# A change to a kernel

A Trainium2 kernel in raw Bass. Each change is traced through the code before it is run; then its result is given, and at the end why.

## The inputs

From the reference program:

~~~python
kernel_name = 'mk_adj_ffn_d1_adj_r2_63d396'
~~~

The reference program's inputs, by name, type and shape:

~~~text
x: float32 [8, 1024, 128]
adj: int32 [8, 1024, 1024]
L0_gnn_W: float32 [256, 128]
L0_gnn_b: float32 [128]
L0_ffn_route_id: int32 [64]
L0_ffn_Wi: float32 [256, 128]
L0_ffn_bi: float32 [256]
L0_ffn_Wr: float32 [2, 16, 256, 256]
L0_ffn_br: float32 [2, 16, 256]
L0_ffn_Ws: float32 [2, 1, 256, 256]
L0_ffn_bs: float32 [2, 1, 256]
L0_ffn_Wo: float32 [128, 256]
L0_ffn_bo: float32 [128]
~~~

## The kernel

This version passes the check below. Parts that the changes do not touch are left out, as marked.

~~~python
from contextlib import ExitStack
import concourse.bass as bass
from concourse import mybir
F32 = mybir.dt.float32
BF16 = mybir.dt.bfloat16
I32 = mybir.dt.int32
ALU = mybir.AluOpType
ACT = mybir.ActivationFunctionType
AX_X = mybir.AxisListType.X
P = 128
TOPK = 25
ROUNDS = 4
EPS = 1e-5
NEG_BIG = -3.0e38
HUBS = 2
SPLITS = 3
CHUNKS = 2
AHEAD = 3
RING = 4
HALF = 13
GROUPS = [(0, 1), (1, 1), (2, 2), (4, 2), (6, 2)]
CAPS = [[9, 8, 7, 7, 7, 7],
# ... lines 23 to 26 left out
def slot_order():
    def of(many):
        return [(g, r, sum(c >= r for c in CAPS[g])) for g in range(len(GROUPS)) if GROUPS[g][1] == many
                for r in range(1, CAPS[g][0] + 1)]
    two, one = of(2), of(1)
    order = two[:len(two) - len(one)]
    for a, b in zip(two[len(two) - len(one):], one):
        order += [a, b]
    return order
SLOTS = slot_order()
NS = len(SLOTS)
def gnn_ffn_program(nc, x, adj, gnn_W, gnn_b, route_id, Wi, bi, Wr, br, Ws, bs, Wo, bo, out):
    B, N, C = x.shape
    IT = N // P
    T = B * IT
    TT = IT - HUBS
    COLS = TT * P
    CW = COLS // CHUNKS
    HID = Wi.shape[0]
    HC = HID // P
    L, NE = Wr.shape[0], Wr.shape[1]
    E1 = NE + 1
    NB = L * NE + L + 1
    NG = len(GROUPS)
    BANK = 512
    SMALL = 7 + 2 * SPLITS
    TABROW = N + P
    WROW = HC * HID + HC
    ZROWS = 16
    ZEROS = -(-B * TABROW // (P * ZROWS))
    NW = L * E1
    CAP_RUNS = [(g, t, t + n, CAPS[g][t]) for g in range(NG) for t in range(TT)
                for n in [sum(c == CAPS[g][t] for c in CAPS[g][t:])] if t == 0 or CAPS[g][t] != CAPS[g][t - 1]]
    CONSTS = NG + 9
    assert HC == 2 and L == 2 and all(w == TT for _, _, w in SLOTS[0:2])
    ORDER = [2, 3, 4, 5, 6, 7, 0, 1]
    TR_AT = {3: 0, 4: 1, 5: 2, 6: 3, 7: 4, 8: 5}
    PICK_AT = {9: (0, 0), 10: (0, 1), 11: (1, 0), 12: (1, 1)}
    MOST_AT = {11: 0, 13: 1}
    RANK_AT = {14 + jt: jt for jt in range(IT)}
    TOP_AT = [9, 10, 11, 13, 14, 15, 16, 18, 19, 20, 21, 23, 24, 25, 26, 27]
    REDUCE_AT = {5: (0, 0), 12: (0, 1), 17: (1, 0), 22: (1, 1)}
    W_AT = {12: [(0, 0), (0, 1)], 13: [(1, 0), (1, 1)]}
    LAYER_AT = [{14 + i: i for i in range(IT)}, {22 + i: i for i in range(IT)}]
    OUT_AT = {30: 0, 31: 1}
    WEIGHTS_AT = [4 + m if m < 6 else NS + m - 6 for m in range(NW)]
# ... lines 73 to 77 left out
    table = nc.dram_tensor("feature_table", [B * TABROW, C], F32, kind="Internal").ap()
    table_b = table.rearrange("(b r) c -> b r c", b=B)
    folded = nc.dram_tensor("folded_weights", [L * E1, P, WROW], F32, kind="Internal").ap()
    wr_t = Wr.rearrange("l e (j p) d -> (l e) p j d", p=P)
    ws_t = Ws.rearrange("l s (j p) d -> (l s) p j d", p=P)
    with ExitStack() as ctx:
        def sb(name, shape, dt=F32):
            return ctx.enter_context(nc.sbuf_tensor(name, shape, dt))
        def pb(name, shape, dt=F32):
            return ctx.enter_context(nc.psum_tensor(name, shape, dt))
        def sem(name):
            return ctx.enter_context(nc.semaphore(name))
        ident = sb("ident", [P, P])
        identb = sb("identb", [P, P], BF16)
        before = sb("before", [P, P], BF16)
        onesb = sb("onesb", [P, P], BF16)
        pick = sb("pick", [P, IT, NG + 1], BF16)
        down = sb("down", [P, N])
        ranks = sb("ranks", [P, 32])
        base = sb("base", [P, B])
        lane = sb("lane", [P, 1])
        spread = sb("spread", [P, TOPK])
        caps = sb("caps", [NG + 1, B, TT])
        gw = sb("gw", [P, 2, C])
        bias_rows = sb("bias_rows", [SPLITS, 2, BANK // C, C], BF16)
        wiT = sb("wiT", [P, HID])
        woT = sb("woT", [P, HC, C])
        biasT = sb("biasT", [P, HC, NB])
        bias = sb("bias", [P, E1, L, HC])
# ... lines 107 to 119 left out
        adj_sb = sb("adj_sb", [P, 4, N], I32)
        mask = sb("mask", [P, 2, N], BF16)
        at = sb("at", [P, IT, COLS], BF16)
        rank = sb("rank", [P, 2, IT, COLS], BF16)
        onehot = sb("onehot", [P, RING, 2, COLS], BF16)
        acc = sb("acc", [P, 2, COLS])
        aggT = sb("aggT", [P, COLS])
        most = sb("most", [NG + 1, B * TT])
        overb = sb("overb", [NG + 1, B * TT], BF16)
        over = sb("over", [1, B * TT], I32)
        over_any = sb("over_any", [1, 1], I32)
        score = sb("score", [P, HUBS, N])
        top = sb("top", [P, HUBS, 8 * ROUNDS])
        idx = sb("idx", [P, 2, HUBS, TOPK], I32)
        floor = sb("floor", [P, 2, HUBS])
# ... lines 135 to 154 left out
        NIN = 4
        NST = 4
# ... lines 157 to 163 left out
        prep_f = [p[:, :].bitcast(F32) for p in prep_ps]
        s_memset = sem("s_memset")
        s_const = sem("s_const")
# ... lines 167 to 185 left out
        s_tab = [sem(f"s_tab{i}") for i in range(2)]
        s_adj = [sem(f"s_adj{i}") for i in range(4)]
        s_scored = sem("s_scored")
        s_mask = sem("s_mask")
        s_tr = sem("s_tr")
        s_at = sem("s_at")
        s_cnt = sem("s_cnt")
        s_most = sem("s_most")
        s_rank = sem("s_rank")
        s_q = sem("s_q")
        s_onehot = sem("s_onehot")
        s_slot = sem("s_slot")
        s_max = sem("s_max")
        s_agg = sem("s_agg")
# ... lines 200 to 221 left out
        s_overb = sem("s_overb")
        s_overs = sem("s_overs")
        s_over = sem("s_over")
# ... lines 225 to 247 left out
        def positions():
            for s in range(B + 2):
                for p in range(NS):
                    yield s, p
        def weights_at(s, p, late):
            at_ = s * NS + p - late
            return [m for m in range(NW) if WEIGHTS_AT[m] == at_]
        def matrix(m):
            return (m, NE) if m < L else ((m - L) // NE, (m - L) % NE)
# ... lines 257 to 272 left out
        def _(sp):
            def load_x(b):
                sp.dma_start(xs[:, b % 3, :, :], x_t[b]).then_inc(s_x[b % 3], 16)
            def load_adj(b, q):
                sp.dma_start(adj_sb[:, q % 4, :], adj_t[b * IT + ORDER[q]]).then_inc(s_adj[q % 4], 16)
            def load_w(m):
                sp.dma_start(w_in[m % NIN], ws_t[m] if m < L else wr_t[m - L]).then_inc(s_wload[m % NIN], 16)
# ... lines 280 to 297 left out
            for s, p in positions():
                k = s - 2
                if p == 0 and 0 <= k < B:
                    if k == 0:
                        sp.wait_ge(s_route, 1)
                        for i in range(NST):
                            sp.wait_ge(s_wstore[i], 16 * len(range(i, NW, NST)))
                    for i in range(IT):
                        e = sp.value_load(route[0:1, k * IT + i:k * IT + i + 1], min_val=0, max_val=NE)
                        if k > 0:
                            sp.wait_ge(s_r[1], (k - 1) * IT + i + 1)
                        sp.dma_start(wst[:, i, :], folded[bass.ds(e, 1)].rearrange("a p w -> (a p) w")
                                     ).then_inc(s_w[i], 16)
                if s < B:
                    if 3 <= p < 5:
                        sp.wait_ge(s_mask, s * TT + p - 2)
                        load_adj(s, p + 1)
                    if 5 <= p < 7:
                        sp.wait_ge(s_mask, s * TT + p - 2)
                        load_adj(s, p + 1)
                    if p == 11 and s + 1 < B:
                        sp.wait_ge(s_mask, s * TT + TT)
                        load_adj(s + 1, 0)
                        load_adj(s + 1, 1)
                        if s >= 2:
                            sp.wait_ge(s_var2, s - 1)
# ... lines 324 to 351 left out
            def tile_again(t, b, one, dma):
                sp.dma_start(adj_sb[:, 0, :], adj_t[bass.ds(t, 1)].rearrange("a p n -> (a p) n")).then_inc(r_adj, 16)
                sp.dma_start(xs[:, 0, 0, :], x_rows[bass.ds(t, 1)].rearrange("a p c -> (a p) c")).then_inc(r_x, 16)
                e = sp.value_load(route[0:1, bass.ds(t, 1)], min_val=0, max_val=NE)
                for l in range(L):
                    sp.dma_start(wst[:, l, :], folded[bass.ds(e + l * E1, 1)].rearrange("a p w -> (a p) w")
                                 ).then_inc(r_w[l], 16)
                sp.wait_ge(s_const, CONSTS)
                sp.wait_ge(r_y, one)
                sp.dma_start(out_rows[bass.ds(t, 1)].rearrange("a p c -> (a p) c"), y[:, 0, :]).then_inc(r_stored, 16)
                sp.wait_ge(s_const, CONSTS)
                sp.wait_ge(r_stored, dma)
            again(sp, tile_again)
        @block.gpsimd
        def _(pool):
            pool.memset(ident[:, :], 0.0).then_inc(s_memset, 1)
            pool.memset(onesb[:, :], 1.0).then_inc(s_memset, 1)
            pool.memset(pick[:, :, :], 0.0).then_inc(s_memset, 1)
            pool.wait_ge(s_memset, 3)
            pool.affine_select(out=ident[:, :], in_=ident[:, :], compare_op=ALU.not_equal, fill=1.0,
                               base=0, pattern=[[-1, P]], channel_multiplier=1).then_inc(s_memset, 1)
            pool.affine_select(out=before[:, :], in_=onesb[:, :], compare_op=ALU.is_gt, fill=0.0,
                               base=0, pattern=[[1, P]], channel_multiplier=-1).then_inc(s_memset, 1)
            pool.wait_ge(s_memset, 5)
            pool.affine_select(out=before[:, :], in_=before[:, :], compare_op=ALU.not_equal, fill=256.0,
                               base=0, pattern=[[1, P]], channel_multiplier=-1).then_inc(s_const, 1)
            pool.tensor_copy(identb[:, :], ident[:, :]).then_inc(s_const, 1)
            for g, (first, many) in enumerate(GROUPS):
                pool.memset(pick[:, first:first + many, g:g + 1], 1.0).then_inc(s_const, 1)
            pool.memset(pick[:, :, NG:NG + 1], 1.0).then_inc(s_const, 1)
            pool.iota(down[:, :], [[-1, N]], N, channel_multiplier=0,
                      allow_small_or_imprecise_dtypes=True).then_inc(s_const, 1)
            pool.iota(ranks[:, :], [[1, 32]], 1, channel_multiplier=0,
                      allow_small_or_imprecise_dtypes=True).then_inc(s_const, 1)
            pool.iota(base[:, :], [[TABROW, B]], N, channel_multiplier=0,
                      allow_small_or_imprecise_dtypes=True).then_inc(s_const, 1)
            pool.iota(lane[:, :], [[1, 1]], 0, channel_multiplier=1,
                      allow_small_or_imprecise_dtypes=True).then_inc(s_const, 1)
            pool.memset(gath[:, 0:ZROWS, :], 0.0).then_inc(s_const, 1)
            pool.memset(caps[:, :, :], float(TOPK)).then_inc(s_const, 1)
            pool.wait_ge(s_const, CONSTS)
            for q in range(4):
                pool.wait_ge(s_adj[q], 16)
            for z in range(0, B * TABROW, P * ZROWS):
                rows = min(ZROWS, (B * TABROW - z) // P)
                pool.dma_start(table[z:z + P * rows].rearrange("(p t) c -> p t c", p=P), gath[:, 0:rows, :]
                               ).then_inc(s_zero, 16)
            for g, t0, t1, cap in CAP_RUNS:
                pool.affine_select(out=caps[:, :, t0:t1], in_=caps[:, :, t0:t1], compare_op=ALU.not_equal,
                                   fill=float(cap), base=-g, pattern=[[0, B], [0, t1 - t0]], channel_multiplier=1)
                pool.drain()
            pool.wait_ge(s_zero, 16 * ZEROS)
            def first_rest(b):
                pool.wait_ge(s_hi, b + 1)
                pool.tensor_tensor(rest[:, :, :], xn[:, b % 3, :, :], xsplit[:, b % 2, 0],
                                   ALU.subtract).then_inc(s_rest, 1)
            def second_rest(b):
                pool.wait_ge(s_mid, b + 1)
                pool.tensor_tensor(xsplit[:, b % 2, 2], rest[:, :, :], xsplit[:, b % 2, 1],
                                   ALU.subtract).then_inc(s_split, 1)
            def gather(b, h, entries, signal, reduced):
                pool.wait_ge(s_idx, b * HUBS + h + 1)
                if b + h > 0:
                    pool.wait_ge(reduced, b * HUBS + h)
                pool.wait_ge(s_tab[b % 2], 16 * (b // 2 + 1))
                for j in entries:
                    pool.indirect_dma_start(gath[:, j, :], None, table,
                                            bass.IndirectOffsetOnAxis(ap=idx[:, b % 2, h, j:j + 1], axis=0)
                                            ).then_inc(signal, 16)
# ... lines 421 to 429 left out
            def tile_again(t, b, one, dma):
                pool.wait_ge(s_const, CONSTS)
                pool.wait_ge(r_idx, one)
                for j in range(TOPK):
                    pool.indirect_dma_start(gath[:, j, :], None, table,
                                            bass.IndirectOffsetOnAxis(ap=idx[:, 0, 0, j:j + 1], axis=0)
                                            ).then_inc(r_gath, 16)
            again(pool, tile_again)
        @block.scalar
        def _(act):
            act.wait_ge(s_const, CONSTS)
            def normalise(to, source, t):
                return act.activation(to, source, ACT.Identity, bias=shift1[:, t], scale=rstd1[:, t])
            def finish(k, p):
                if p == 0:
                    for g in range(2):
                        act.wait_ge(s_nT, 3 * k + g + 1)
                        act.activation(xnT[:, 4 * g:4 * g + 4, :].rearrange("p t c -> p (t c)"),
                                       ffn_ps[1 - g][:, :], ACT.Copy).then_inc(s_nTc, 1)
                if p == 1:
                    act.wait_ge(s_nT, 3 * k + 3)
                    act.activation(hubT[:, :, :].rearrange("p t c -> p (t c)"), ffn_ps[1][:, 0:HUBS * C],
                                   ACT.Copy).then_inc(s_nTc, 1)
                if p == 7:
                    act.wait_ge(s_var2, k + 1)
                    act.activation(std2[:, :], mv2[:, :, 1], ACT.Sqrt).then_inc(s_std2, 1)
                if p in (8, 9):
                    g = p - 8
                    if k > 0:
                        act.wait_ge(s_out[g], 16 * k)
                    act.wait_ge(s_norm2, k + 1)
                    for i in range(4 * g, 4 * g + 4):
                        ins = act.activation(h0[:, i, :], x1[:, i, :], ACT.Identity, bias=shift2[:, i:i + 1],
                                             scale=r2[:, i:i + 1])
                    ins.then_inc(s_h0, 1)
                if p in (10, 11):
                    g = p - 10
                    act.wait_ge(s_h0T, 2 * k + g + 1)
                    act.activation(h0T[:, 4 * g:4 * g + 4, :].rearrange("p t c -> p (t c)"),
                                   ffn_ps[1 - g][:, :], ACT.Copy).then_inc(s_h0c, 1)
                for g, j in W_AT.get(p, []):
                    act.wait_ge(s_in, 4 * k + 2 * g + j + 1)
                    act.activation(hT[:, 0, j, 4 * g:4 * g + 4, :].rearrange("p t c -> p (t c)"),
                                   ffn_ps[1 - j][:, :], ACT.Relu, bias=biasT[:, j, NB - 1:NB]).then_inc(s_inr, 1)
                for l in range(L):
                    if p in LAYER_AT[l]:
                        i = LAYER_AT[l][p]
                        act.wait_ge(s_l[l], k * IT + i + 1)
                        for j in range(HC):
                            ins = act.activation(hT[:, 1 - l, j, i, :], ffn_ps[(i + 1) % 2][:, j * P:(j + 1) * P],
                                                 ACT.Relu, bias=wst[:, i, HC * HID + j:HC * HID + j + 1])
                        ins.then_inc(s_r[l], 1)
            def prepare(s, p):
                if p in TR_AT:
                    n = TR_AT[p]
                    act.wait_ge(s_tr, s * TT + n + 1)
                    act.activation(at[:, :, n * P:(n + 1) * P],
                                   prep_ps[n % 2][:, :].rearrange("p (j i) -> p j i", j=IT),
                                   ACT.Square).then_inc(s_at, 1)
                if p in RANK_AT:
                    jt = RANK_AT[p]
                    for c in range(CHUNKS):
                        act.wait_ge(s_rank, 2 * IT * s + 2 * jt + c + 1)
                        if jt == 0 and c == 0 and s >= 2:
                            act.wait_ge(s_agg, s - 1)
# ... lines 495 to 499 left out
                if 9 <= p < 13:
# ... lines 501 to 509 left out
                    if p == 12:
                        ins.then_inc(s_xn, 1)
                if p == 13:
                    act.wait_ge(s_xn, s + 1)
# ... lines 514 to 518 left out
                    act.activation(xsplit[:, s % 2, 1], rest[:, :, :], ACT.Copy).then_inc(s_mid, 1)
            for s, p in positions():
                for m in weights_at(s, p, 2):
                    l, e = matrix(m)
                    act.wait_ge(s_wfold, m + 1)
                    act.dma_start(folded[l * E1 + e], wst[:, m % NST, :]).then_inc(s_wstore[m % NST], 16)
                if s < B and 2 <= p < 2 + TT:
                    n = p - 2
                    q = ORDER.index(n + HUBS)
                    act.wait_ge(s_adj[q % 4], 32 * s + 16 * (q // 4 + 1))
                    if n >= 2 or s > 0:
                        act.wait_ge(s_tr, s * TT + n - 1)
                    act.activation(mask[:, n % 2, :], adj_sb[:, q % 4, :], ACT.Sign).then_inc(s_mask, 1)
                if 2 <= s:
                    finish(s - 2, p)
                if s < B:
                    prepare(s, p)
            def tile_again(t, b, one, dma):
                one_tile = bass.ds(t, 1)
                act.wait_ge(s_const, CONSTS)
                act.wait_ge(r_x, dma)
                normalise(rest[:, 0, :], xs[:, 0, 0, :], one_tile).then_inc(r_xn, 1)
                act.wait_ge(s_const, CONSTS)
                act.wait_ge(r_T, one)
                act.activation(xnT[:, 0, :], ffn_ps[0][:, 0:C], ACT.Copy)
                act.activation(hubT[:, 0, :], ffn_ps[1][:, 0:C], ACT.Copy).then_inc(r_Tc, 1)
                act.wait_ge(s_const, CONSTS)
                act.wait_ge(r_var, one)
                act.activation(std2[:, 0:1], mv2[:, 0, 1:2], ACT.Sqrt).then_inc(r_std, 1)
                act.wait_ge(s_const, CONSTS)
                act.wait_ge(r_h0T, one)
                act.activation(h0T[:, 0, :], ffn_ps[1][:, 0:C], ACT.Copy).then_inc(r_h0c, 1)
                act.wait_ge(s_const, CONSTS)
                act.wait_ge(r_in, one)
                for j in range(HC):
                    ins = act.activation(hT[:, 0, j, 0, :], slot_ps[0][:, j * P:(j + 1) * P], ACT.Relu,
                                         bias=biasT[:, j, NB - 1:NB])
                ins.then_inc(r_inr, 1)
                for l in range(L):
                    act.wait_ge(s_const, CONSTS)
                    act.wait_ge(r_l[l], one)
                    for j in range(HC):
                        ins = act.activation(hT[:, 1 - l, j, 0, :], ffn_ps[l][:, j * P:(j + 1) * P], ACT.Relu,
                                             bias=wst[:, l, HC * HID + j:HC * HID + j + 1])
                    ins.then_inc(r_r[l], 1)
            again(act, tile_again)
        @block.tensor
        def _(pe):
            pe.wait_ge(s_const, CONSTS)
            def start_with_bias(bank, which):
                pe.matmul(bank, onesb[0:SPLITS, :], bias_rows[:, which].rearrange("p t c -> p (t c)"),
                          start=True, stop=False)
# ... lines 571 to 659 left out
            def prepare(s, p):
                if p in TR_AT:
                    n = TR_AT[p]
                    pe.wait_ge(s_mask, s * TT + n + 1)
                    if n >= 2:
                        pe.wait_ge(s_at, s * TT + n - 1)
                    elif s > 0:
                        pe.wait_ge(s_q, 2 * IT * s)
                    for jt in range(IT):
                        mm = pe.transpose(prep_ps[n % 2][:, jt * P:(jt + 1) * P],
                                          mask[:, n % 2, jt * P:(jt + 1) * P], identb[:, :])
                    mm.then_inc(s_tr, 1)
                if p in PICK_AT:
                    c, part = PICK_AT[p]
                    pe.wait_ge(s_at, (s + 1) * TT)
                    for jt in range(part * IT // 2, (part + 1) * IT // 2):
                        mm = pe.matmul(prep_f[c][0:NG + 1, 0:CW], pick[:, jt, :], at[:, jt, c * CW:(c + 1) * CW],
                                       start=(jt == 0), stop=(jt == IT - 1))
                    if part == 1:
                        mm.then_inc(s_cnt, 1)
                if p in RANK_AT:
                    jt = RANK_AT[p]
                    second = [f for f, many in GROUPS if many == 2 and f + 1 == jt]
                    for c in range(CHUNKS):
                        if jt == 0:
                            pe.wait_ge(s_most, CHUNKS * s + c + 1)
                        else:
                            pe.wait_ge(s_q, 2 * IT * s + 2 * jt + c - 1)
                        cols = slice(c * CW, (c + 1) * CW)
                        mm = pe.matmul(prep_f[c][:, 0:CW], before[:, :], at[:, jt, cols],
                                       start=True, stop=not second)
                        if second:
# ... lines 692 to 703 left out
            for s, p in positions():
# ... lines 705 to 712 left out
                for m in weights_at(s, p, 0):
# ... lines 714 to 716 left out
                    for kc in range(HC):
                        for hc in range(HC):
                            mm = pe.transpose(ffn_ps[m % 2][:, (kc * HC + hc) * P:(kc * HC + hc + 1) * P],
                                              w_in[m % NIN][:, hc, kc * P:(kc + 1) * P], ident[:, :])
                    mm.then_inc(s_wT, 1)
            pe.wait_ge(s_overb, 1)
            pe.matmul(prep_f[0][0:1, 0:B * TT], onesb[0:NG + 1, 0:1], overb[:, :], start=True,
                      stop=True).then_inc(s_overs, 1)
            def tile_again(t, b, one, dma):
                pe.wait_ge(s_const, CONSTS)
                pe.wait_ge(r_xn, one)
                pe.transpose(ffn_ps[0][:, 0:P], rest[:, 0, :], ident[:, :])
                pe.wait_ge(s_const, CONSTS)
                pe.wait_ge(r_hub, one)
                pe.transpose(ffn_ps[1][:, 0:P], hub[:, 0, :], ident[:, :]).then_inc(r_T, 1)
                pe.wait_ge(s_const, CONSTS)
                pe.wait_ge(r_Tc, one)
                start_with_bias(ffn_ps[0][:, :], 0)
                pe.matmul(ffn_ps[0][:, 0:C], xnT[:, 0, :], gw[:, 0, :], start=False, stop=False)
                pe.matmul(ffn_ps[0][:, 0:C], hubT[:, 0, :], gw[:, 1, :], start=False, stop=True).then_inc(r_gnn, 1)
                pe.wait_ge(s_const, CONSTS)
                pe.wait_ge(r_h0, one)
                pe.transpose(ffn_ps[1][:, 0:P], h0[:, 0, :], ident[:, :]).then_inc(r_h0T, 1)
                pe.wait_ge(s_const, CONSTS)
                pe.wait_ge(r_h0c, one)
                for j in range(HC):
                    mm = pe.matmul(slot_ps[0][:, j * P:(j + 1) * P], wiT[:, j * P:(j + 1) * P], h0T[:, 0, :],
                                   start=True, stop=True)
                mm.then_inc(r_in, 1)
                for l in range(L):
                    pe.wait_ge(s_const, CONSTS)
                    pe.wait_ge(r_w[l], dma)
                    pe.wait_ge(r_r[l - 1] if l else r_inr, one)
                    for j in range(HC):
                        for kc in range(HC):
                            c0 = kc * HID + j * P
                            mm = pe.matmul(ffn_ps[l][:, j * P:(j + 1) * P], wst[:, l, c0:c0 + P],
                                           hT[:, l, kc, 0, :], start=(kc == 0), stop=(kc == HC - 1))
                    mm.then_inc(r_l[l], 1)
                pe.wait_ge(s_const, CONSTS)
                pe.wait_ge(r_r[L - 1], one)
                start_with_bias(slot_ps[1][:, 0:BANK], 1)
                for kc in range(HC):
                    mm = pe.matmul(slot_ps[1][:, 0:C], hT[:, 0, kc, 0, :], woT[:, kc, :], start=False,
                                   stop=(kc == HC - 1))
                mm.then_inc(r_o, 1)
            again(pe, tile_again)
        @block.vector
        def _(dve):
            def step(ins):
                dve.drain()
            dve.wait_ge(s_const, CONSTS)
            def newton_rstd(out_r, v, sd, tmp):
                r, e = tmp[:, 0, :], tmp[:, 1, :]
                step(dve.reciprocal(r, sd))
                step(dve.tensor_tensor(e, r, r, ALU.mult))
                step(dve.tensor_tensor(e, e, v, ALU.mult))
                step(dve.tensor_scalar(e, e, -0.5, 1.5, ALU.mult, ALU.add))
                step(dve.tensor_tensor(out_r, r, e, ALU.mult))
            def one_hot(n):
                b, p = divmod(n, NS)
                g, r, wide = SLOTS[p]
                first, many = GROUPS[g]
                if r == 1:
                    dve.wait_ge(s_q, 2 * IT * b + 2 * (first + many))
                dve.tensor_scalar(onehot[:, n % RING, 0:many, 0:wide * P],
                                  rank[:, b % 2, first:first + many, 0:wide * P], ranks[:, r - 1:r], None,
                                  ALU.is_equal).then_inc(s_onehot, 1)
            def fold_slot(b, p):
                n = b * NS + p
                cols = SLOTS[p][2] * P
                dve.wait_ge(s_slot, n + 1)
                if p < 2:
                    dve.tensor_scalar(acc[:, p, :], slot_ps[n % 2][:, 0:cols], 0.0, None, ALU.max).then_inc(s_max, 1)
                else:
                    dve.tensor_tensor(acc[:, p % 2, 0:cols], slot_ps[n % 2][:, 0:cols], acc[:, p % 2, 0:cols],
                                      ALU.max).then_inc(s_max, 1)
            def merge(b):
                dve.drain()
                if b > 0:
                    dve.wait_ge(s_gnn, 2 * b)
                dve.tensor_tensor(aggT[:, :], acc[:, 0, :], acc[:, 1, :], ALU.max).then_inc(s_agg, 1)
                dve.drain()
            def prepare(s, p):
# ... lines 801 to 806 left out
                if p == 2:
# ... lines 808 to 810 left out
                    dve.drain()
                    dve.tensor_scalar(mv[:, :, 1], mv[:, :, 1], EPS, None, ALU.add).then_inc(s_var1, 1)
                if p == 3:
                    dve.wait_ge(s_std1, s + 1)
                    newton_rstd(rstd1[:, own], mv[:, :, 1], std[:, :], newton)
                    dve.scalar_tensor_tensor(out=shift1[:, own], in0=mv[:, :, 0], scalar=-1.0, in1=rstd1[:, own],
                                             op0=ALU.mult, op1=ALU.mult).then_inc(s_norm1, 1)
                if p in MOST_AT:
                    c = MOST_AT[p]
                    dve.wait_ge(s_cnt, CHUNKS * s + c + 1)
                    t0 = s * TT + c * TT // CHUNKS
                    dve.tensor_reduce(most[:, t0:t0 + TT // CHUNKS],
                                      prep_f[c][0:NG + 1, 0:CW].rearrange("p (t i) -> p t i", i=P),
                                      AX_X, ALU.max).then_inc(s_most, 1)
                if p in TOP_AT:
                    top_piece(s, TOP_AT.index(p))
            def top_piece(s, n):
                h = n % HUBS
                if n < HUBS:
                    q = ORDER.index(h)
                    dve.wait_ge(s_adj[q % 4], 32 * s + 16 * (q // 4 + 1))
                    dve.scalar_tensor_tensor(out=score[:, h, :], in0=adj_sb[:, q % 4, :], scalar=0.0,
                                             in1=down[:, :], op0=ALU.not_equal,
                                             op1=ALU.mult).then_inc(s_scored, 1)
                    return
                r, what = divmod(n // HUBS - 1, 2)
                dve.drain()
                if what == 0:
                    dve.max(top[:, h, 8 * r:8 * r + 8], score[:, h, :])
                else:
                    dve.match_replace(score[:, h, :], top[:, h, 8 * r:8 * r + 8], score[:, h, :], 0.0)
                if what == 0 and r == ROUNDS - 1:
                    dve.drain()
                    if s >= 2:
                        dve.wait_ge(s_hub, HUBS * (s - 1))
                    dve.tensor_scalar(floor[:, s % 2, h:h + 1], top[:, h, TOPK:TOPK + 1], 0.0, NEG_BIG,
                                      ALU.is_gt, ALU.mult)
                    dve.tensor_scalar(spread[:, :], top[:, h, 0:TOPK], 0.0, lane[:, 0:1], ALU.is_equal, ALU.mult)
                    dve.drain()
                    dve.scalar_tensor_tensor(out=idx[:, s % 2, h, :], in0=spread[:, :], scalar=base[:, s:s + 1],
                                             in1=top[:, h, 0:TOPK], op0=ALU.add, op1=ALU.subtract
                                             ).then_inc(s_idx, 1)
            def larger(to, a, c):
                ins = dve.tensor_tensor(to, a, c, ALU.max)
                dve.drain()
                return ins
# ... lines 857 to 893 left out
            def fold_weights(m):
                l, e = matrix(m)
                if m == 0:
                    dve.wait_ge(s_setup, 1)
                    dve.tensor_copy(wiT[:, :], slot_ps[0][:, 0:HID])
                    dve.tensor_copy(woT[:, :, :].rearrange("p j n -> p (j n)"), slot_ps[0][:, HID:HID + HC * C])
                    step(dve.tensor_copy(biasT[:, :, :].rearrange("p j n -> p (j n)"), slot_ps[1][:, 0:HC * NB]))
                    for ll in range(L):
                        for j in range(HC):
                            shared = biasT[:, j, L * NE + ll:L * NE + ll + 1]
                            dve.tensor_scalar(bias[:, 0:NE, ll, j], biasT[:, j, ll * NE:(ll + 1) * NE], shared, None,
                                              ALU.add)
                            dve.tensor_copy(bias[:, NE, ll, j:j + 1], shared)
                    dve.drain()
                    split_biases()
                    rf, ok = route_f[:, 0, :], route_f[:, 1, :]
                    step(dve.tensor_copy(rf, route_in[:, :]))
                    step(dve.tensor_scalar(ok, rf, 0.0, None, ALU.is_ge))
                    step(dve.scalar_tensor_tensor(out=ok, in0=rf, scalar=float(NE), in1=ok, op0=ALU.is_lt,
                                                  op1=ALU.mult))
                    step(dve.scalar_tensor_tensor(out=rf, in0=rf, scalar=float(NE), in1=ok, op0=ALU.subtract,
                                                  op1=ALU.mult))
                    dve.tensor_scalar(route[:, :], rf, float(NE), None, ALU.add).then_inc(s_route, 1)
                dve.wait_ge(s_wT, m + 1)
                if m >= NST:
                    dve.wait_ge(s_wstore[m % NST], 16 * (m // NST))
                o = wst[:, m % NST, 0:HC * HID]
                dve.tensor_copy(wst[:, m % NST, HC * HID:WROW], bias[:, e, l, :])
                if m < L:
                    step(dve.tensor_copy(wsI[:, l, :], ffn_ps[m % 2][:, :]))
                    for j in range(HC):
                        c0 = j * HID + j * P
                        dve.tensor_tensor(wsI[:, l, c0:c0 + P], wsI[:, l, c0:c0 + P], ident[:, :], ALU.add)
                    dve.drain()
                    dve.tensor_copy(o, wsI[:, l, :]).then_inc(s_wfold, 1)
                else:
                    dve.tensor_tensor(o, ffn_ps[m % 2][:, :], wsI[:, l, :], ALU.add).then_inc(s_wfold, 1)
            def finish(k, p):
                if p in (4, 6):
                    g = (p - 4) // 2
                    dve.wait_ge(s_gnn, 2 * k + g + 1)
                    dve.scalar_tensor_tensor(out=x1[:, 4 * g:4 * g + 4, :].rearrange("p t c -> p (t c)"),
                                             in0=ffn_ps[g][:, :], scalar=0.0,
                                             in1=xs[:, k % 3, 4 * g:4 * g + 4, :].rearrange("p t c -> p (t c)"),
                                             op0=ALU.max, op1=ALU.add)
                    dve.drain()
                    for i in range(4 * g, 4 * g + 4):
                        dve.bn_stats(st2[:, i, :], x1[:, i, :])
                if p == 7:
                    dve.drain()
                    for i in range(IT):
                        dve.bn_aggr(mv2[:, i, :], st2[:, i, :])
                    dve.drain()
                    dve.tensor_scalar(mv2[:, :, 1], mv2[:, :, 1], EPS, None, ALU.add).then_inc(s_var2, 1)
                if p == 8:
                    dve.wait_ge(s_std2, k + 1)
                    newton_rstd(r2[:, :], mv2[:, :, 1], std2[:, :], newton)
                    dve.scalar_tensor_tensor(out=shift2[:, :], in0=mv2[:, :, 0], scalar=-1.0, in1=r2[:, :],
                                             op0=ALU.mult, op1=ALU.mult).then_inc(s_norm2, 1)
                if p in (31, 32):
                    g = p - 31
                    dve.wait_ge(s_o, 2 * k + g + 1)
                    dve.tensor_tensor(y[:, 4 * g:4 * g + 4, :].rearrange("p t c -> p (t c)"), ffn_ps[1 - g][:, :],
                                      x1[:, 4 * g:4 * g + 4, :].rearrange("p t c -> p (t c)"),
                                      ALU.add).then_inc(s_y, 1)
            for s, p in positions():
                if 1 <= s <= B:
# ... lines 961 to 969 left out
                    prepare(s, p)
                if 1 <= s <= B and p in REDUCE_AT:
                    reduce_half(s - 1, *REDUCE_AT[p])
                for m in weights_at(s, p, 1):
                    fold_weights(m)
                if (s, p) == (B, 0):
                    step(dve.tensor_tensor(overb[:, :], most[:, :], caps[:, :, :].rearrange("p b t -> p (b t)"),
                                           ALU.is_gt))
                    dve.tensor_copy(overb[:, 0:1], overb[:, 0:1]).then_inc(s_overb, 1)
            dve.wait_ge(s_overs, 1)
            dve.tensor_scalar(over[:, :], prep_f[0][0:1, 0:B * TT], 0.5, None, ALU.is_gt)
            step(dve.tensor_reduce(most[0:1, 0:1], prep_f[0][0:1, 0:B * TT], AX_X, ALU.max))
            dve.tensor_scalar(over_any[:, :], most[0:1, 0:1], 0.5, None, ALU.is_gt).then_inc(s_over, 1)
            gathered = dve.alloc_register("gathered")
            dve.reg_mov(gathered, 0)
            def tile_again(t, b, one, dma):
                dve.reg_add(gathered, gathered, 16 * TOPK)
                dve.wait_ge(s_const, CONSTS)
                dve.wait_ge(r_adj, dma)
                step(dve.scalar_tensor_tensor(out=score[:, 0, :], in0=adj_sb[:, 0, :], scalar=0.0, in1=down[:, :],
                                              op0=ALU.not_equal, op1=ALU.mult))
                for r in range(ROUNDS):
                    step(dve.max(top[:, 0, 8 * r:8 * r + 8], score[:, 0, :]))
                    if r < ROUNDS - 1:
                        step(dve.match_replace(score[:, 0, :], top[:, 0, 8 * r:8 * r + 8], score[:, 0, :], 0.0))
                dve.tensor_scalar(floor[:, 0, 0:1], top[:, 0, TOPK:TOPK + 1], 0.0, NEG_BIG, ALU.is_gt, ALU.mult)
                step(dve.tensor_scalar(idx[:, 0, 0, :], top[:, 0, 0:TOPK], -1.0, base[:, bass.ds(b, 1)],
                                       ALU.mult, ALU.add).then_inc(r_idx, 1))
                dve.wait_ge(s_const, CONSTS)
                dve.wait_ge(r_gath, gathered)
                step(dve.tensor_reduce(half_max[:, :], gath[:, :, :].rearrange("p k c -> p c k"), AX_X, ALU.max))
                step(dve.tensor_scalar(hub[:, 0, :], half_max[:, :], floor[:, 0, 0:1], None, ALU.max
                                       ).then_inc(r_hub, 1))
                dve.wait_ge(s_const, CONSTS)
                dve.wait_ge(r_gnn, one)
                step(dve.scalar_tensor_tensor(out=x1[:, 0, :], in0=ffn_ps[0][:, 0:C], scalar=0.0,
                                              in1=xs[:, 0, 0, :], op0=ALU.max, op1=ALU.add))
                step(dve.bn_stats(st2[:, 0, :], x1[:, 0, :]))
                step(dve.bn_aggr(mv2[:, 0, :], st2[:, 0, :]))
                step(dve.tensor_scalar(mv2[:, 0, 1:2], mv2[:, 0, 1:2], EPS, None, ALU.add).then_inc(r_var, 1))
                dve.wait_ge(s_const, CONSTS)
                dve.wait_ge(r_std, one)
                newton_rstd(r2[:, 0:1], mv2[:, 0, 1:2], std2[:, 0:1], newton[:, :, 0:1])
                step(dve.tensor_scalar(h0[:, 0, :], x1[:, 0, :], mv2[:, 0, 0:1], r2[:, 0:1], ALU.subtract,
                                       ALU.mult).then_inc(r_h0, 1))
                dve.wait_ge(s_const, CONSTS)
                dve.wait_ge(r_o, one)
                step(dve.tensor_tensor(y[:, 0, :], slot_ps[1][:, 0:C], x1[:, 0, :], ALU.add).then_inc(r_y, 1))
            again(dve, tile_again)
_INS = ['x', 'adj', 'L0_gnn_W', 'L0_gnn_b', 'L0_ffn_route_id', 'L0_ffn_Wi', 'L0_ffn_bi', 'L0_ffn_Wr', 'L0_ffn_br',
        'L0_ffn_Ws', 'L0_ffn_bs', 'L0_ffn_Wo', 'L0_ffn_bo']
_OUTS = [((8, 1024, 128), 'float32')]
def kernel(**inputs):
# ... lines 1023 to 1028 left out
    for name in _INS:
        a = _np.ascontiguousarray(inputs[name])
        arrays[f"in_{name}_dram"] = a
        args.append(nc.dram_tensor(f"in_{name}_dram", a.shape, _mybir.dt.from_np(a.dtype), kind="ExternalInput").ap())
    for i, (shape, dtype) in enumerate(_OUTS):
        dt = _mybir.dt.from_np(_np.dtype(dtype))
        args.append(nc.dram_tensor(f"out_{i}_dram", shape, dt, kind="ExternalOutput").ap())
# ... lines 1036 to 1040 left out
~~~

## The check

Each version is built for the chip and then run in the instruction-level simulator with its race detector on. The run must end, and the outputs must be finite and agree with the reference within bounds. A version can fail by a data race, a semaphore race, a deadlock, NaN or inf, wrong values, a read of memory that it has not written, or a refusal by the build. The simulator fills memory that was never written with NaN and refuses most reads of bytes that still belong to an earlier tile. The race detector takes semaphore waits and drains, with what follows from them, as order. Queue order serves between TensorE's matmuls and transposes, except in the row-tile case below; on another engine it does not order a compute instruction's write after an earlier compute instruction's read, whatever the distance. It also counts as data races, when nothing orders them, two engines on one PSUM bank and 32-partition quadrant, reads included; two matmuls from different row tiles of one tiling mode into one bank and quadrant; and two Pool instructions in which different Q7 cores both read or both write the same 16 partitions, the cores being counted from each operand's start partition. A wait on an engine's compute instruction covers its earlier compute instructions. Most reads of SBUF or PSUM bytes last written under another tensor's name are refused, padding included.

## Change 1, to the kernel above

~~~diff
--- before.py
+++ after.py
@@ -55,14 +55,13 @@
     ZROWS = 16
     ZEROS = -(-B * TABROW // (P * ZROWS))
     NW = L * E1
+    GROUP_COLS = [(first * P, (first + many) * P) for first, many in GROUPS]
     CAP_RUNS = [(g, t, t + n, CAPS[g][t]) for g in range(NG) for t in range(TT)
                 for n in [sum(c == CAPS[g][t] for c in CAPS[g][t:])] if t == 0 or CAPS[g][t] != CAPS[g][t - 1]]
-    CONSTS = NG + 9
+    CONSTS = 8 + len(CAP_RUNS)
     assert HC == 2 and L == 2 and all(w == TT for _, _, w in SLOTS[0:2])
     ORDER = [2, 3, 4, 5, 6, 7, 0, 1]
-    TR_AT = {3: 0, 4: 1, 5: 2, 6: 3, 7: 4, 8: 5}
-    PICK_AT = {9: (0, 0), 10: (0, 1), 11: (1, 0), 12: (1, 1)}
-    MOST_AT = {11: 0, 13: 1}
+    TR_AT = {2: 0, 4: 1, 6: 2, 8: 3, 10: 4, 12: 5}
     RANK_AT = {14 + jt: jt for jt in range(IT)}
     TOP_AT = [9, 10, 11, 13, 14, 15, 16, 18, 19, 20, 21, 23, 24, 25, 26, 27]
     REDUCE_AT = {5: (0, 0), 12: (0, 1), 17: (1, 0), 22: (1, 1)}
@@ -91,13 +90,14 @@
         identb = sb("identb", [P, P], BF16)
         before = sb("before", [P, P], BF16)
         onesb = sb("onesb", [P, P], BF16)
-        pick = sb("pick", [P, IT, NG + 1], BF16)
         down = sb("down", [P, N])
         ranks = sb("ranks", [P, 32])
         base = sb("base", [P, B])
         lane = sb("lane", [P, 1])
         spread = sb("spread", [P, TOPK])
-        caps = sb("caps", [NG + 1, B, TT])
+        caps = sb("caps", [P, B, TT, NG])
+        count = sb("count", [P, B, TT, NG])
+        degree = sb("degree", [P, B * TT])
         gw = sb("gw", [P, 2, C])
         bias_rows = sb("bias_rows", [SPLITS, 2, BANK // C, C], BF16)
         wiT = sb("wiT", [P, HID])
@@ -124,8 +124,8 @@
         onehot = sb("onehot", [P, RING, 2, COLS], BF16)
         acc = sb("acc", [P, 2, COLS])
         aggT = sb("aggT", [P, COLS])
-        most = sb("most", [NG + 1, B * TT])
-        overb = sb("overb", [NG + 1, B * TT], BF16)
+        above = sb("above", [P, B * TT])
+        overb = sb("overb", [P, B * TT], BF16)
         over = sb("over", [1, B * TT], I32)
         over_any = sb("over_any", [1, 1], I32)
         score = sb("score", [P, HUBS, N])
@@ -189,8 +189,6 @@
         s_mask = sem("s_mask")
         s_tr = sem("s_tr")
         s_at = sem("s_at")
-        s_cnt = sem("s_cnt")
-        s_most = sem("s_most")
         s_rank = sem("s_rank")
         s_q = sem("s_q")
         s_onehot = sem("s_onehot")
@@ -309,12 +307,10 @@
                         sp.dma_start(wst[:, i, :], folded[bass.ds(e, 1)].rearrange("a p w -> (a p) w")
                                      ).then_inc(s_w[i], 16)
                 if s < B:
-                    if 3 <= p < 5:
-                        sp.wait_ge(s_mask, s * TT + p - 2)
-                        load_adj(s, p + 1)
-                    if 5 <= p < 7:
-                        sp.wait_ge(s_mask, s * TT + p - 2)
-                        load_adj(s, p + 1)
+                    if p in (2, 4, 6, 8):
+                        q = 3 + p // 2
+                        sp.wait_ge(s_mask, s * TT + q - 3)
+                        load_adj(s, q)
                     if p == 11 and s + 1 < B:
                         sp.wait_ge(s_mask, s * TT + TT)
                         load_adj(s + 1, 0)
@@ -366,19 +362,15 @@
         def _(pool):
             pool.memset(ident[:, :], 0.0).then_inc(s_memset, 1)
             pool.memset(onesb[:, :], 1.0).then_inc(s_memset, 1)
-            pool.memset(pick[:, :, :], 0.0).then_inc(s_memset, 1)
-            pool.wait_ge(s_memset, 3)
+            pool.wait_ge(s_memset, 2)
             pool.affine_select(out=ident[:, :], in_=ident[:, :], compare_op=ALU.not_equal, fill=1.0,
                                base=0, pattern=[[-1, P]], channel_multiplier=1).then_inc(s_memset, 1)
             pool.affine_select(out=before[:, :], in_=onesb[:, :], compare_op=ALU.is_gt, fill=0.0,
                                base=0, pattern=[[1, P]], channel_multiplier=-1).then_inc(s_memset, 1)
-            pool.wait_ge(s_memset, 5)
+            pool.wait_ge(s_memset, 4)
             pool.affine_select(out=before[:, :], in_=before[:, :], compare_op=ALU.not_equal, fill=256.0,
                                base=0, pattern=[[1, P]], channel_multiplier=-1).then_inc(s_const, 1)
             pool.tensor_copy(identb[:, :], ident[:, :]).then_inc(s_const, 1)
-            for g, (first, many) in enumerate(GROUPS):
-                pool.memset(pick[:, first:first + many, g:g + 1], 1.0).then_inc(s_const, 1)
-            pool.memset(pick[:, :, NG:NG + 1], 1.0).then_inc(s_const, 1)
             pool.iota(down[:, :], [[-1, N]], N, channel_multiplier=0,
                       allow_small_or_imprecise_dtypes=True).then_inc(s_const, 1)
             pool.iota(ranks[:, :], [[1, 32]], 1, channel_multiplier=0,
@@ -388,7 +380,8 @@
             pool.iota(lane[:, :], [[1, 1]], 0, channel_multiplier=1,
                       allow_small_or_imprecise_dtypes=True).then_inc(s_const, 1)
             pool.memset(gath[:, 0:ZROWS, :], 0.0).then_inc(s_const, 1)
-            pool.memset(caps[:, :, :], float(TOPK)).then_inc(s_const, 1)
+            for g, t0, t1, cap in CAP_RUNS:
+                pool.memset(caps[:, :, t0:t1, g], float(cap)).then_inc(s_const, 1)
             pool.wait_ge(s_const, CONSTS)
             for q in range(4):
                 pool.wait_ge(s_adj[q], 16)
@@ -396,10 +389,6 @@
                 rows = min(ZROWS, (B * TABROW - z) // P)
                 pool.dma_start(table[z:z + P * rows].rearrange("(p t) c -> p t c", p=P), gath[:, 0:rows, :]
                                ).then_inc(s_zero, 16)
-            for g, t0, t1, cap in CAP_RUNS:
-                pool.affine_select(out=caps[:, :, t0:t1], in_=caps[:, :, t0:t1], compare_op=ALU.not_equal,
-                                   fill=float(cap), base=-g, pattern=[[0, B], [0, t1 - t0]], channel_multiplier=1)
-                pool.drain()
             pool.wait_ge(s_zero, 16 * ZEROS)
             def first_rest(b):
                 pool.wait_ge(s_hi, b + 1)
@@ -485,7 +474,7 @@
                     act.wait_ge(s_tr, s * TT + n + 1)
                     act.activation(at[:, :, n * P:(n + 1) * P],
                                    prep_ps[n % 2][:, :].rearrange("p (j i) -> p j i", j=IT),
-                                   ACT.Square).then_inc(s_at, 1)
+                                   ACT.Sign).then_inc(s_at, 1)
                 if p in RANK_AT:
                     jt = RANK_AT[p]
                     for c in range(CHUNKS):
@@ -522,13 +511,16 @@
                     l, e = matrix(m)
                     act.wait_ge(s_wfold, m + 1)
                     act.dma_start(folded[l * E1 + e], wst[:, m % NST, :]).then_inc(s_wstore[m % NST], 16)
-                if s < B and 2 <= p < 2 + TT:
-                    n = p - 2
+                if s < B and p + 1 in TR_AT:
+                    n = TR_AT[p + 1]
                     q = ORDER.index(n + HUBS)
                     act.wait_ge(s_adj[q % 4], 32 * s + 16 * (q // 4 + 1))
                     if n >= 2 or s > 0:
                         act.wait_ge(s_tr, s * TT + n - 1)
-                    act.activation(mask[:, n % 2, :], adj_sb[:, q % 4, :], ACT.Sign).then_inc(s_mask, 1)
+                    for g, (c0, c1) in enumerate(GROUP_COLS):
+                        ins = act.activation(mask[:, n % 2, c0:c1], adj_sb[:, q % 4, c0:c1], ACT.Square,
+                                             accum_out=count[:, s, n, g:g + 1])
+                    ins.then_inc(s_mask, 1)
                 if 2 <= s:
                     finish(s - 2, p)
                 if s < B:
@@ -669,20 +661,12 @@
                         mm = pe.transpose(prep_ps[n % 2][:, jt * P:(jt + 1) * P],
                                           mask[:, n % 2, jt * P:(jt + 1) * P], identb[:, :])
                     mm.then_inc(s_tr, 1)
-                if p in PICK_AT:
-                    c, part = PICK_AT[p]
-                    pe.wait_ge(s_at, (s + 1) * TT)
-                    for jt in range(part * IT // 2, (part + 1) * IT // 2):
-                        mm = pe.matmul(prep_f[c][0:NG + 1, 0:CW], pick[:, jt, :], at[:, jt, c * CW:(c + 1) * CW],
-                                       start=(jt == 0), stop=(jt == IT - 1))
-                    if part == 1:
-                        mm.then_inc(s_cnt, 1)
                 if p in RANK_AT:
                     jt = RANK_AT[p]
                     second = [f for f, many in GROUPS if many == 2 and f + 1 == jt]
                     for c in range(CHUNKS):
                         if jt == 0:
-                            pe.wait_ge(s_most, CHUNKS * s + c + 1)
+                            pe.wait_ge(s_at, (s + 1) * TT)
                         else:
                             pe.wait_ge(s_q, 2 * IT * s + 2 * jt + c - 1)
                         cols = slice(c * CW, (c + 1) * CW)
@@ -720,7 +704,7 @@
                                               w_in[m % NIN][:, hc, kc * P:(kc + 1) * P], ident[:, :])
                     mm.then_inc(s_wT, 1)
             pe.wait_ge(s_overb, 1)
-            pe.matmul(prep_f[0][0:1, 0:B * TT], onesb[0:NG + 1, 0:1], overb[:, :], start=True,
+            pe.matmul(prep_f[0][0:1, 0:B * TT], onesb[:, 0:1], overb[:, :], start=True,
                       stop=True).then_inc(s_overs, 1)
             def tile_again(t, b, one, dma):
                 pe.wait_ge(s_const, CONSTS)
@@ -815,13 +799,6 @@
                     newton_rstd(rstd1[:, own], mv[:, :, 1], std[:, :], newton)
                     dve.scalar_tensor_tensor(out=shift1[:, own], in0=mv[:, :, 0], scalar=-1.0, in1=rstd1[:, own],
                                              op0=ALU.mult, op1=ALU.mult).then_inc(s_norm1, 1)
-                if p in MOST_AT:
-                    c = MOST_AT[p]
-                    dve.wait_ge(s_cnt, CHUNKS * s + c + 1)
-                    t0 = s * TT + c * TT // CHUNKS
-                    dve.tensor_reduce(most[:, t0:t0 + TT // CHUNKS],
-                                      prep_f[c][0:NG + 1, 0:CW].rearrange("p (t i) -> p t i", i=P),
-                                      AX_X, ALU.max).then_inc(s_most, 1)
                 if p in TOP_AT:
                     top_piece(s, TOP_AT.index(p))
             def top_piece(s, n):
@@ -973,13 +950,18 @@
                 for m in weights_at(s, p, 1):
                     fold_weights(m)
                 if (s, p) == (B, 0):
-                    step(dve.tensor_tensor(overb[:, :], most[:, :], caps[:, :, :].rearrange("p b t -> p (b t)"),
-                                           ALU.is_gt))
-                    dve.tensor_copy(overb[:, 0:1], overb[:, 0:1]).then_inc(s_overb, 1)
+                    dve.wait_ge(s_at, B * TT)
+                    dve.tensor_reduce(degree[:, :], count[:, :, :, :].rearrange("p b t g -> p (b t) g"), AX_X, ALU.add)
+                    dve.tensor_tensor(caps[:, :, :, :], count[:, :, :, :], caps[:, :, :, :], ALU.is_gt)
+                    dve.drain()
+                    step(dve.tensor_reduce(above[:, :], caps[:, :, :, :].rearrange("p b t g -> p (b t) g"), AX_X,
+                                           ALU.max))
+                    dve.scalar_tensor_tensor(out=overb[:, :], in0=degree[:, :], scalar=float(TOPK), in1=above[:, :],
+                                             op0=ALU.is_gt, op1=ALU.max).then_inc(s_overb, 1)
             dve.wait_ge(s_overs, 1)
             dve.tensor_scalar(over[:, :], prep_f[0][0:1, 0:B * TT], 0.5, None, ALU.is_gt)
-            step(dve.tensor_reduce(most[0:1, 0:1], prep_f[0][0:1, 0:B * TT], AX_X, ALU.max))
-            dve.tensor_scalar(over_any[:, :], most[0:1, 0:1], 0.5, None, ALU.is_gt).then_inc(s_over, 1)
+            step(dve.tensor_reduce(above[0:1, 0:1], prep_f[0][0:1, 0:B * TT], AX_X, ALU.max))
+            dve.tensor_scalar(over_any[:, :], above[0:1, 0:1], 0.5, None, ALU.is_gt).then_inc(s_over, 1)
             gathered = dve.alloc_register("gathered")
             dve.reg_mov(gathered, 0)
             def tile_again(t, b, one, dma):
~~~

### Trace

1. The hunks in order.
 - Constants: `GROUP_COLS` is new. `CONSTS` becomes `8 + len(CAP_RUNS)`. `TR_AT` is respaced to even positions 2 to 12. `PICK_AT` and `MOST_AT` go.
 - SBUF: `pick`, `most` go. `caps` becomes [P, B, TT, NG]. `count`, `degree`, `above` are new. `overb` widens to 128 partitions.
 - Semaphores: `s_cnt`, `s_most` go.
 - SP: adjacency loads q=4..7 move to p = 2, 4, 6, 8.
 - Pool: the memset and increments of `pick` go, the `s_memset` thresholds become 2 and 4, `caps` is filled by one memset per run, and the affine_select loop with its drains goes.
 - ScalarE: `at` uses `Sign`. `mask` uses five `Square` activations with `accum_out` into `count`.
 - TensorE: the pick matmuls go. The first rank matmul waits on `s_at`. The last matmul uses `onesb[:, 0:1]`.
 - VectorE: the reductions into `most` go. A new overflow computation runs at (B, 0). `above` replaces `most` at the end.

2. `s_memset`. The memsets of `ident` and `onesb` give 2, and `pool.wait_ge(s_memset, 2)` is met. The two affine_selects give 4, and `pool.wait_ge(s_memset, 4)` is met. Both thresholds match their producers.

3. `s_const` in the old code, as a calibration. The increments are `before` 1, `identb` 1, the `pick` loop NG = 5, the last `pick` memset 1, four iotas (`down`, `ranks`, `base`, `lane`) 4, `gath` 1, `caps` 1. The sum is 14, and `NG + 9` is 14. The printed lines therefore supplied the whole count, one increment each.

4. `s_const` in the new code. What remains is `before` 1, `identb` 1, the four iotas 4, and `gath` 1, which is 7. The loop `for g, t0, t1, cap in CAP_RUNS: pool.memset(caps[:, :, t0:t1, g], float(cap)).then_inc(s_const, 1)` adds `len(CAP_RUNS)`. The total is `7 + len(CAP_RUNS)`, whereas `CONSTS` is `8 + len(CAP_RUNS)`. Could the loop run one extra time? It iterates exactly over the list whose length is in the constant, so the exact contents of `CAPS` cancel.

5. Could the missing increment come from elsewhere? The Pool section from the first memset to `pool.wait_ge(s_const, CONSTS)` is printed without a gap, and the two Pool hunks join through the unchanged remainder of the `ranks` iota and the `base` iota. The diff adds no other `.then_inc(s_const, ...)`. The old exact match of 14 accounts for the old constant, so no removed hidden producer is implied. The lines left out are unchanged by the diff; the printed code shows no other producer of this semaphore.

6. Consequence. Pool stops at `pool.wait_ge(s_const, CONSTS)` with the semaphore one short. All its earlier instructions have finished by then and nothing later in Pool's stream raises `s_const`. ScalarE begins with `act.wait_ge(s_const, CONSTS)`, TensorE with `pe.wait_ge(s_const, CONSTS)`, VectorE with `dve.wait_ge(s_const, CONSTS)`. All four stop there. SP can issue its early loads, but at s = 0, p = 2 `sp.wait_ge(s_mask, s * TT + q - 3)` needs ScalarE's first mask, so it stops too. The Trainium skill's page on debugging hangs lists an unsatisfiable semaphore wait among the usual causes of a hang.

7. SP loads against masks, for s = 0. With q = 4 at p = 2 the wait is for `s_mask` 1: mask n = 0, read from adj slot 0, is made at p = 1 because `TR_AT[2]` = 0. With q = 5, 6, 7 at p = 4, 6, 8 the waits are for 2, 3, 4, which are n = 1, 2, 3 from slots 1, 2, 3. The next batch's loads at p = 11 wait for 6, after n = 5 at p = 11 on ScalarE. No cycle arises here.

8. Mask reuse and `at`. For n = 2 ScalarE waits for `s_tr` 1, the transpose of n = 0, before rewriting `mask[:, 0]`. Each TensorE transpose with n >= 2 waits for `s_at` n - 1 before reusing its `prep_ps` bank. With s > 0, n = 0 and 1 wait for `s_q` 16·s, which stands after the previous rank reads. The first rank matmul waits for `s_at` 6(s+1) and so covers the last `at` write. These orders hold.

9. The `count` values. Group slices are [0,128), [128,256), [256,512), [512,768), [768,1024); they cover the 1024 columns once. `Square` of a 0/1 edge equals itself, and the accumulator sums it per partition, so each cell holds a row's count in a group; values other than 0/1 could change the counts, and the input generator is not printed. VectorE reads all cells only after `s_at` B·TT = 48; each `s_at` follows a transpose that followed `s_mask`, which stands on the last of the five activations and covers the earlier ones.

10. VectorE at (B, 0). `degree` reads `count` and the in-place `caps` comparison reads `count` and `caps`; a drain separates both from the reduction into `above`, and `step` drains before the last operation reads `degree` and `above`. `overb` [128, 48] pairs with `onesb[:, 0:1]` [128, 1] for a [1, 48] output, within one bank. Every name has a writer before its first read.

11. Build legality. The new operands are SBUF memsets with a strided destination on Pool, SBUF activations with an accumulator on ScalarE, and three-free-dim SBUF operands on VectorE. None gives Pool a PSUM operand. Added space is small: `caps` and `count` are 960 bytes each per partition, and `pick` is freed.

12. Weighing. The new counting data path shows no ordering fault in the printed lines, but the constant is one above the number of increments, on every schedule and before any compute engine does its first work. The forecast is a run that never gets past the `s_const` wait.

Verdict before the run: it deadlocks (chance of passing: 2 in 100).

### Result

The version deadlocked.

~~~text
DeadlockException: Deadlock detected!
simulate(): machine quiescent with 5 timeline(s) still parked — deadlock:
  The program has branches, so an instruction said to be still to come may never run.
  Core 0: PE is stuck at I-5585 (EventSemaphore, just before kernel.py:681): s_const (Sem101) is 20 and must be >= 21. Everything found on this core that adds to it has run; PL I-2484 (Memset, kernel.py:384) is the last in program order.
  Core 0: ACT is stuck at I-3954 (EventSemaphore, just before kernel.py:521): s_const (Sem101) is 20 and must be >= 21. Everything found on this core that adds to it has run; PL I-2484 (Memset, kernel.py:384) is the last in program order.
  Core 0: DVE is stuck at I-10781 (EventSemaphore, just before kernel.py:790): s_const (Sem101) is 20 and must be >= 21. Everything found on this core that adds to it has run; PL I-2484 (Memset, kernel.py:384) is the last in program order.
  Core 0: PL is stuck at I-2488 (EventSemaphore, just before kernel.py:390): s_const (Sem101) is 20 and must be >= 21. Everything found on this core that adds to it has run; PL I-2484 (Memset, kernel.py:384) is the last in program order.
  Core 0: SP is stuck at I-75 (DMACopy, kernel.py:275): s_mask (Sem136) is 0 and must be >= 1. ACT I-3959 (Activation, kernel.py:521) would add 1, but comes 6 instructions after I-3954, where ACT is stuck; 47 more instructions would add to it.
~~~

## Trying a fix

Step 4 found it: 7 increments remain outside the run loop, while `CONSTS` adds 8. PE, ACT, DVE and PL hold at `s_const` 20 of 21, so `CAP_RUNS` has 13 entries. SP's wait on `s_mask` follows from ACT's. The constant must match the existing producers; no initialiser is missing.

~~~diff
--- before.py
+++ after.py
@@ -59,5 +59,5 @@
     CAP_RUNS = [(g, t, t + n, CAPS[g][t]) for g in range(NG) for t in range(TT)
                 for n in [sum(c == CAPS[g][t] for c in CAPS[g][t:])] if t == 0 or CAPS[g][t] != CAPS[g][t - 1]]
-    CONSTS = 8 + len(CAP_RUNS)
+    CONSTS = 7 + len(CAP_RUNS)
     assert HC == 2 and L == 2 and all(w == TT for _, _, w in SLOTS[0:2])
     ORDER = [2, 3, 4, 5, 6, 7, 0, 1]
~~~

Seven increments plus 13 from the runs make 20, the new `CONSTS`, so every wait on it is met only after the last initialiser. All these waits share the name, later ones included. The respaced masks and transposes, the accumulator counts and the comparison at (B, 0) now run for the first time. Their printed orders hold; a dependence of left-out lines on the removed `s_cnt` or `s_most` order is the main risk. Chance of passing: 87 in 100.

The patched version passed the check.

The run confirms that 20 increments meet the threshold, and that the hidden orders the forecast worried about raised no failure in the simulator; the patched version was not run on a chip. The patch cures the fault: it removes no wait, no increment and no part of the change, and adds no order. Every wait on `s_const` at `CONSTS` takes the new value, so the printed code shows no other place to mend.

## Why change 1 failed

The rule comes from the code: every engine that waits for `s_const` to reach `CONSTS` needs at least that many increments, and needs no fewer than all of them to be sure of every initialiser. Before the change `NG + 9` equalled the number of producers exactly. On a chip the short count would never be met either: the debugging page of the Trainium skill lists unsatisfiable semaphore waits as a cause of hangs (not run).

The trace in hindsight. The forecast of a deadlock was right. Step 4 decided it; step 3 made the old count sound and step 6 named all five parked engines.

Step 12 is false in "before any compute engine does its first work": Pool had already run its memsets, affine_selects, copy and iotas, which is how `s_const` got as far as it did.

Step 5 leaned in part on left-out lines holding no producer. The message settles that, since everything found that adds to the semaphore has run.

The pass of the patched version, which differs only in the constant, bears out for the simulator what steps 7 to 11 say of order and legality; no chip run shows it.

To carry over. When a change touches the increments of a semaphore whose threshold is a hand-written formula, or the formula itself, recount every producer line and compare the sum with the formula, keeping a loop's length symbolic if it appears on both sides.
